# A change to a kernel

A Trainium2 kernel in Tile for eight cores. Each change is traced through the code before it is run; then its result is given, and at the end why.

## The inputs

From the reference program:

~~~python
kernel_name = 'mk_xattn_ffn_d1_seqx_r8_0e5efb'
~~~

The reference program's inputs, by name, type and shape, before any split over the cores:

~~~text
x: bfloat16 [16, 128, 256]
ctx_2048: bfloat16 [16, 128, 256]
mask_Bx1x2048_fk1: bfloat16 [16, 1, 256]
L0_xattn_Wq: bfloat16 [128, 128]
L0_xattn_bq: bfloat16 [128]
L0_xattn_Wk: bfloat16 [128, 128]
L0_xattn_bk: bfloat16 [128]
L0_xattn_Wv: bfloat16 [128, 128]
L0_xattn_bv: bfloat16 [128]
L0_ffn_w_norm: bfloat16 [256]
L0_ffn_w_gv: bfloat16 [2048, 256]
L0_ffn_w_out: bfloat16 [256, 1024]
~~~

## The kernel

This version passes the check below.

~~~python
import math
import concourse.bass as bass
import concourse.tile as tile
from concourse import mybir
from concourse.libnrt import PhysicalAddress
from concourse.replica_groups import get_dma_mask_from_physical
from concourse.masks import make_identity
BF = mybir.dt.bfloat16
F16 = mybir.dt.float16
F32 = mybir.dt.float32
ALU = mybir.AluOpType
ACTF = mybir.ActivationFunctionType
AX = mybir.AxisListType
CORES = ("core_a", "core_b", "hbm")
ALL = [list(range(8))]
EPS = 1e-5
MAGIC = 1536.0
NOK = 8 * 68 * 128 - 0.5
ISQ = 1.0 / math.sqrt(8.0)
def input_shard_spec():
    return {
        "x": (CORES, None, None),
        "ctx_2048": (CORES, None, None),
        "mask_Bx1x2048_fk1": (CORES, None, None),
        "L0_ffn_w_gv": (CORES, None),
        "L0_ffn_w_out": (None, CORES),
    }
def kernel(tc, ins, outs):
    nc = tc.nc
    out = outs[0]
    et = mybir.EngineType
    order = {et.PE, et.DVE, et.Activation, et.Pool, et.SP}
    with (
        tc.manual_schedule(engines=order),
        tc.sbuf_pool(name="const", bufs=1) as cp,
        tc.sbuf_pool(name="work", bufs=2) as wp,
        tc.sbuf_pool(name="exps", bufs=6) as ep,
        tc.psum_pool(name="pbig", bufs=2) as pb,
        tc.psum_pool(name="pmm", bufs=2) as pm,
        tc.psum_pool(name="pone", bufs=1) as p1,
    ):
        x_sb = cp.tile([128, 2, 256], BF, name="x_sb")
        c_sb = cp.tile([128, 2, 256], BF, name="c_sb")
        wq = cp.tile([128, 128], BF, name="wq")
        wk = cp.tile([128, 128], BF, name="wk")
        wv = cp.tile([128, 128], BF, name="wv")
        bq = cp.tile([128, 1], BF, name="bq")
        bk = cp.tile([128, 1], BF, name="bk")
        bv = cp.tile([128, 128], BF, name="bv")
        ms = cp.tile([128, 4], BF, name="ms")
        wn = cp.tile([128, 256], BF, name="wn")
        wgv = cp.tile([128, 2, 256], BF, name="wgv")
        wo = cp.tile([128, 2, 128], BF, name="wo")
        nc.scalar.preload_act_table_set("natural_log_exp_and_others")
        x_in = ins["x"][:, :, :].rearrange("b c t -> c b t")
        c_in = ins["ctx_2048"][:, :, :].rearrange("b c t -> c b t")
        dz = cp.tile([128, 128], BF, name="dz")
        nc.vector.memset(dz[:], 0.0)
        nc.sync.dma_start(out=x_sb[:, 0, :], in_=x_in[:, 0, :])
        nc.gpsimd.dma_start(out=c_sb[:, 0, :], in_=c_in[:, 0, :])
        nc.scalar.dma_start(out=wk[:], in_=ins["L0_xattn_Wk"][:, :])
        nc.sync.dma_start(out=wq[:], in_=ins["L0_xattn_Wq"][:, :])
        nc.scalar.dma_start(out=bk[:], in_=ins["L0_xattn_bk"][:].rearrange("(p o) -> p o", o=1))
        nc.sync.dma_start(out=bq[:], in_=ins["L0_xattn_bq"][:].rearrange("(p o) -> p o", o=1))
        nc.sync.dma_start(out=wgv[:], in_=ins["L0_ffn_w_gv"][:, :].rearrange("(k p) d -> p k d", p=128))
        nc.sync.dma_start(out=wo[:], in_=ins["L0_ffn_w_out"][:, :].rearrange("(k p) h -> p k h", p=128))
        nc.sync.dma_start(out=wv[:], in_=ins["L0_xattn_Wv"][:, :])
        nc.sync.dma_start(out=c_sb[:, 1, :], in_=c_in[:, 1, :])
        nc.sync.dma_start(out=ms[:], in_=ins["mask_Bx1x2048_fk1"][:, 0, :].rearrange("b (k p) -> p (b k)", p=128))
        nc.sync.dma_start(out=x_sb[:, 1, :], in_=x_in[:, 1, :])
        nc.sync.dma_start(out=wn[:], in_=ins["L0_ffn_w_norm"][:].partition_broadcast(128))
        nc.sync.dma_start(out=bv[:], in_=ins["L0_xattn_bv"][:].partition_broadcast(128))
        ident = cp.tile([128, 128], BF, name="ident")
        make_identity(nc, ident[:])
        pw = cp.tile([128, 4], F32, name="pw")
        nc.vector.memset(pw[:], -0.5)
        nc.vector.memset(pw[:, 1:2], 0.5)
        nc.vector.memset(pw[:, 2:3], -1.0)
        ones = cp.tile([128, 128], F32, name="ones")
        nc.vector.memset(ones[:], 2.0 ** -19)
        eps = cp.tile([128, 1], F32, name="eps")
        nc.vector.memset(eps[:], EPS)
        magic = cp.tile([128, 1], F32, name="magic")
        nc.vector.memset(magic[:], MAGIC)
        nmagic = cp.tile([128, 1], F32, name="nmagic")
        nc.vector.memset(nmagic[:], -MAGIC)
        kg = cp.tile([128, 2, 4, 256], F16, name="kg")
        wu = p1.tile([128, 512], F32, name="wu", tag="po")
        def warm(n):
            for _ in range(n):
                nc.tensor.matmul(wu[:, 0:128], dz[:], dz[:], start=True, stop=True)
        ones_bf = cp.tile([128, 128], BF, name="ones_bf")
        nc.gpsimd.memset(ones_bf[:], 1.0)
        nc.vector.memset(kg[:, 0], 0.0)
        ident16 = cp.tile([128, 128], F16, name="ident16")
        nc.vector.tensor_copy(ident16[:], ident[:])
        cen = cp.tile([128, 2, 258], F16, name="cen")
        nc.gpsimd.memset(cen[:], -1.0 / 256.0)
        for i in range(2):
            nc.gpsimd.tensor_scalar(cen[:, i, 128 * i : 128 * i + 128], ident[:], -1.0 / 256.0, None, ALU.add)
        nc.gpsimd.memset(cen[:, :, 256:257], 0.0)
        nc.gpsimd.memset(cen[:, :, 257:258], 1.0 / 256.0)
        mjf = cp.tile([128, 4], F32, name="mjf")
        nc.vector.reduce_sum(mjf[:], ident[:].rearrange("p (g j d) -> p j g d", g=4, j=4), axis=AX.XY)
        st = cp.tile([128, 2, 6], F32, name="st")
        mv = cp.tile([128, 2, 2], F32, name="mv")
        vps = cp.tile([128, 2], F32, name="vps")
        rst = cp.tile([128, 2], F32, name="rst")
        xn = cp.tile([128, 2, 256], F16, name="xn")
        wqT = cp.tile([128, 128], BF, name="wqT")
        wkT = cp.tile([128, 128], BF, name="wkT")
        wvT = cp.tile([128, 128], BF, name="wvT")
        def flip(w, wt, eng, pool=pm, tag="mm"):
            pt = pool.tile([128, 128], BF, name="pt", tag=tag)
            nc.tensor.transpose(pt[:], w[:], ident[:])
            if eng is nc.scalar:
                eng.copy(wt[:], pt[:])
            else:
                eng.tensor_copy(wt[:], pt[:])
        kf = cp.tile([128, 256], F16, name="kf")
        qm = cp.tile([128, 2, 4, 256], F16, name="qm")
        q_sb = cp.tile([128, 256], F16, name="q_sb")
        v_sb = cp.tile([128, 4, 16, 9], F16, name="v_sb")
        bq32 = cp.tile([128, 1], F32, name="bq32")
        bqj = cp.tile([128, 4], F32, name="bqj")
        bk32 = cp.tile([128, 1], F32, name="bk32")
        ms32 = cp.tile([128, 4], F32, name="ms32")
        cm = cp.tile([128, 4, 258], F16, name="cm")
        xhi = cp.tile([128, 2, 258], BF, name="xhi")
        xlo = cp.tile([128, 2, 258], BF, name="xlo")
        e16 = 16.0 * EPS / math.sqrt(1.0 + EPS)
        ehi = math.ldexp(round(math.ldexp(e16, 20)), -20)
        nc.vector.memset(xhi[:, :, 257:258], 0.0)
        nc.vector.memset(xlo[:, :, 257:258], 0.0)
        nc.vector.memset(xhi[:, :, 256:257], ehi)
        nc.vector.memset(xlo[:, :, 256:257], e16 - ehi)
        wall = cp.tile([128, 8, 512], BF, name="wall")
        wall2 = cp.tile([128, 8, 256], BF, name="wall2")
        mw = cp.tile([128, 2], F32, name="mw")
        mwe = cp.tile([128, 1], F32, name="mwe")
        wnf = cp.tile([128, 256], F32, name="wnf")
        wraw = cp.tile([128, 768], BF, name="wraw")
        wsum = cp.tile([128, 2], F32, name="wsum")
        wsall = cp.tile([128, 8, 2], F32, name="wsall")
        def k_mm(b, pool=pm, tag="mm"):
            pk = pool.tile([128, 256], F32, name="pk", tag=tag)
            nc.tensor.matmul(pk[:], wkT[:], c_sb[:, b, :], start=True, stop=True)
            return pk
        def q_mm(b, pool=pm, tag="mm"):
            pq = pool.tile([128, 256], F32, name="pq", tag=tag)
            nc.tensor.matmul(pq[:], wqT[:], xn[:, b, :], start=True, stop=True)
            return pq
        def gather(dst, src):
            with tc.collective(replica_groups=ALL, shared_outs=[dst], sems=1) as cc:
                (recv,) = cc.sems
                n = cc.remote_dma_broadcast_einops(dst, src, remote_sem=recv, repeat="R p f -> S p R f")
                cc.wait_inc(recv, n, acquire=[dst])
        def vprep_mm():
            pv = p1.tile([128, 4, 128], F32, name="pv", tag="px")
            for i in range(4):
                nc.tensor.matmul(pv[:, i, :], c_sb[:, i // 2, (i % 2) * 128 : (i % 2) * 128 + 128], wvT[:], start=True, stop=True)
            return pv
        def vprep_ev(pv):
            nc.vector.tensor_tensor(
                v_sb[:, :, :, 0:8], pv[:].rearrange("p i (h d) -> p i h d", h=16),
                ms32[:].unsqueeze(2).unsqueeze(3).broadcast_to([128, 4, 16, 8]), ALU.mult)
            nc.vector.tensor_copy(v_sb[:, :, :, 8], ms32[:].unsqueeze(2).broadcast_to([128, 4, 16]))
        def w_flip():
            pw6 = pm.tile([128, 6, 128], BF, name="pw6", tag="mm")
            for d in range(2):
                for k in range(2):
                    nc.tensor.transpose(pw6[:, 2 * d + k, :], wgv[:, k, d * 128 : d * 128 + 128], ident[:])
            for k in range(2):
                nc.tensor.transpose(pw6[:, 4 + k, :], wo[:, k, :], ident[:])
            return pw6
        thr = cp.tile([128, 2], F32, name="thr")
        nthr = cp.tile([128, 2], F32, name="nthr")
        wneg = cp.tile([128, 768], BF, name="wneg")
        wqt = cp.tile([128, 768], BF, name="wqt")
        def w_mean(pws):
            nc.tensor.matmul(pws[:], ones[:], wsall[:].rearrange("p r f -> p (r f)"), start=True, stop=True)
            tot = cp.tile([128, 2], F32, name="tot")
            nc.vector.reduce_sum(tot[:], pws[:].rearrange("p (r f) -> p f r", f=2), axis=AX.X)
            nc.vector.tensor_scalar(tot[:, 1:2], tot[:, 1:2], 2.0, None, ALU.mult)
            nc.vector.tensor_scalar(nthr[:], tot[:], EPS, -0.5, ALU.max, ALU.mult)
            nc.vector.tensor_scalar(thr[:], tot[:], EPS, 0.5, ALU.max, ALU.mult)
            nc.vector.tensor_scalar(mw[:], tot[:], EPS, None, ALU.max)
            nc.vector.tensor_scalar(mwe[:], tot[:, 0:1], EPS, EPS, ALU.max, ALU.mult)
        def w_quant(i):
            lo, hi = ((0, 512), (512, 768))[i]
            nc.vector.tensor_scalar(wneg[:, lo:hi], wraw[:, lo:hi], nthr[:, i : i + 1], -1.0, ALU.is_lt, ALU.mult)
            nc.vector.scalar_tensor_tensor(wqt[:, lo:hi], wraw[:, lo:hi], thr[:, i : i + 1], wneg[:, lo:hi], ALU.is_gt, ALU.add)
        def w_send(i):
            lo, hi = ((0, 512), (512, 768))[i]
            gather((wall, wall2)[i][:], wqt[:, lo:hi])
        okc = cp.tile([128, 68], BF, name="okc")
        okn = cp.tile([128, 1], F32, name="okn")
        okj = cp.tile([128, 68], F32, name="okj")
        flag = cp.tile([128, 1], mybir.dt.int32, name="flag")
        def check_den(b):
            r = rdens[b][:].rearrange("p t h -> p (t h)")
            c = okc[:, 32 * b : 32 * b + 32]
            lo = wp.tile([128, 32], BF, name="lo")
            nc.gpsimd.tensor_scalar(lo[:], r, 1e-35, None, ALU.is_ge)
            nc.gpsimd.tensor_scalar(c, r, 1e25, None, ALU.is_le)
            nc.gpsimd.tensor_tensor(c, c, lo[:], ALU.mult)
        def check_mask():
            one = cp.tile([128, 4], BF, name="one")
            nc.gpsimd.tensor_scalar(one[:], ms32[:], 1.0, None, ALU.is_equal)
            nc.gpsimd.tensor_scalar(okc[:, 64:68], ms32[:], 0.0, None, ALU.is_equal)
            nc.gpsimd.tensor_tensor(okc[:, 64:68], okc[:, 64:68], one[:], ALU.add)
        def check_mm(p):
            nc.tensor.matmul(p[:, 0:68], ones_bf[:], okc[:], start=True, stop=True)
            nc.scalar.activation(okj[:], p[:, 0:68], ACTF.Copy, accum_out=okn[:])
        rdens = {}
        o_all = [cp.tile([128, 8, 256], BF, name=f"o_all{b}") for b in range(2)]
        x1s = {}
        pos = {}
        es = {}
        def pv_mm(b, jp, gp, ks=(0, 1)):
            if b not in pos:
                pos[b] = p1.tile([128, 2, 16, 9], F32, name="po", tag="po")
            steps = [(k, gi, ji, t) for k in ks for gi in range(2) for ji in range(2) for t in range(2)]
            for k, gi, ji, t in steps:
                h = 4 * (2 * gp + gi) + 2 * jp + ji
                at_start = (k, gi, ji, t) == (0, 0, 0, 0) and jp + gp == 0
                at_end = (k, gi, ji, t) == (1, 1, 1, 1) and (jp, gp) == (1, 1 - b)
                nc.tensor.matmul(
                    pos[b][:, t, h, :], es[b, jp, gp, k][:, gi, ji, t * 128 : t * 128 + 128],
                    v_sb[:, 2 * b + k, h, :], start=at_start, stop=at_end)
        def pv_last(t, k):
            if k == 0:
                pool, tag = ((pm, "mm"), (pb, "big"))[t]
                pos["last", t] = pool.tile([128, 2, 2, 9], F32, name="pol", tag=tag)
            for gi in range(2):
                for ji in range(2):
                    e = es[1, 1, 1, 0][:, gi, ji, t * 128 : t * 128 + 128] if k == 0 else es["last", t][:, gi, ji, :]
                    nc.tensor.matmul(
                        pos["last", t][:, gi, ji, :], e, v_sb[:, 2 + k, 4 * (2 + gi) + 2 + ji, :],
                        start=(k + gi + ji == 0), stop=(k + gi + ji == 3))
        def x_center(b):
            m = mv[:, b, 0:1]
            nc.gpsimd.tensor_scalar(xhi[:, b, 0:256], x_sb[:, b, :], m, None, ALU.subtract)
        def x_mask(b):
            for i in (2 * b, 2 * b + 1):
                nc.vector.tensor_scalar(cm[:, i, :], cen[:, i % 2, :], ms32[:, i : i + 1], None, ALU.mult)
        def x_rest(b):
            m = mv[:, b, 0:1]
            nc.vector.scalar_tensor_tensor(xlo[:, b, 0:256], x_sb[:, b, :], m, xhi[:, b, 0:256], ALU.subtract, ALU.subtract)
        def x_add(b, parts=(0, 1, 2, 3)):
            if 0 in parts:
                x1s[b] = p1.tile([128, 258], F32, name="px", tag="px")
            px = x1s[b]
            for i, (w, r) in enumerate((
                    (ident, xhi[:, b, :]), (ident, xlo[:, b, :]), (bv, cm[:, 2 * b, :]), (bv, cm[:, 2 * b + 1, :]))):
                if i in parts:
                    nc.tensor.matmul(px[:], w[:], r, start=(i == 0), stop=False)
        def finish_attn(b):
            po = pos[b]
            rden = wp.tile([128, 2, 16], F32, name="rden")
            at = wp.tile([128, 2, 128], F16, name="at")
            rdens[b], ats[b] = rden, at
            a4 = at[:].rearrange("p t (h d) -> p t h d", h=16)
            parts = ([slice(0, 16)], [slice(0, 10), slice(12, 14)])[b]
            for hs in parts:
                nc.vector.reciprocal(rden[:, :, hs], po[:, :, hs, 8])
            for hs in parts:
                nc.vector.tensor_tensor(
                    a4[:, :, hs, :], po[:, :, hs, 0:8],
                    rden[:, :, hs].unsqueeze(3).broadcast_to([128, 2, hs.stop - hs.start, 8]), ALU.mult)
        def finish_last(t):
            pol, rden, at = pos["last", t], rdens[1], ats[1]
            r2 = rden[:, t].rearrange("p (g j) -> p g j", g=4)[:, 2:4, 2:4]
            nc.vector.reciprocal(r2, pol[:, :, :, 8])
            a4 = at[:, t].rearrange("p (g j d) -> p g j d", g=4, j=4)
            nc.vector.tensor_tensor(
                a4[:, 2:4, 2:4, :], pol[:, :, :, 0:8], r2.unsqueeze(3).broadcast_to([128, 2, 2, 8]), ALU.mult)
        def x1_mm(b):
            for t in range(2):
                nc.tensor.matmul(x1s[b][:], ats[b][:, t, :], cm[:, 2 * b + t, :], start=False, stop=(t == 1))
        ats = {}
        class Ffn:
            def __init__(self, b, tiles=None):
                self.b, self.p, self.g, self.vs = b, {}, {}, {}
                self.squared = False
                self.tiles = {} if tiles is None else tiles
            def t(self, shape, name, dt=F32):
                if name not in self.tiles:
                    self.tiles[name] = wp.tile(shape, dt, name=name)
                return self.tiles[name]
            def square_dve(self):
                px = x1s[self.b]
                st2 = self.t([128, 6], "st2")
                mv2 = self.t([128, 2], "mv2")
                nc.vector.bn_stats(st2[:], px[:, 0:256])
                nc.vector.bn_aggr(mv2[:], st2[:])
                self.z = self.t([128, 2], "z")
                nc.gpsimd.tensor_scalar(self.z[:, 0:1], mv2[:, 1:2], 1.0 + EPS, EPS * EPS, ALU.mult, ALU.add)
            def square_act(self):
                self.z = self.t([128, 2], "z")
                sq = self.t([128, 257], "sq")
                nc.scalar.activation(
                    sq[:], x1s[self.b][:, 0:257], ACTF.Square, scale=math.sqrt((1.0 + EPS) / 256.0), accum_out=self.z[:, 0:1])
                self.squared = True
            def stats(self, hooks=(lambda: None,) * 4):
                px = x1s[self.b]
                if not self.squared:
                    self.square_dve()
                self.si = self.t([128, 1], "si")
                nc.gpsimd.tensor_tensor(self.si[:], self.z[:, 0:1], pw[:, 1:2], ALU.pow)
                hooks[0]()
                xw = self.t([128, 256], "xw")
                nc.vector.tensor_tensor(xw[:], px[:, 0:256], wnf[:], ALU.mult)
                mx = self.t([128, 1], "mx")
                nc.vector.tensor_reduce(mx[:], xw[:], axis=AX.X, op=ALU.max, apply_absolute_value=True)
                hooks[1]()
                s = self.t([128, 1], "s")
                nc.vector.reciprocal(s[:], self.si[:])
                mh = self.t([128, 1], "mh")
                nc.vector.tensor_scalar(mh[:], mx[:], self.si[:], 1.0 / 127.0, ALU.max, ALU.mult)
                hooks[3]()
                ch = self.t([128, 1], "ch")
                nc.vector.reciprocal(ch[:], mh[:])
                sw = self.t([128, 1], "sw")
                nc.vector.tensor_scalar(sw[:], s[:], mwe[:], None, ALU.mult)
                self.q16 = self.t([128, 2, 128], "q16", F16)
                nc.vector.tensor_scalar(self.q16[:].rearrange("p a b -> p (a b)"), xw[:], ch[:], MAGIC, ALU.mult, ALU.add)
                self.a = self.t([128, 1], "a")
                nc.vector.tensor_scalar(self.a[:], mh[:], sw[:], None, ALU.mult)
                hooks[2]()
            def rs_(self):
                z = self.z
                nc.gpsimd.tensor_scalar(
                    z[:, 1:2], z[:, 0:1], 1.0 / (1.0 + EPS), EPS - EPS * EPS / (1.0 + EPS), ALU.mult, ALU.add)
                self.rs = self.t([128, 1], "rs")
                self.u = self.t([128, 1025], "u")
                nc.gpsimd.tensor_tensor(self.rs[:], z[:, 1:2], pw[:, 0:1], ALU.pow)
            def qflip_pe(self):
                self.pqt = pm.tile([128, 2, 128], F16, name="pqt", tag="mm")
                for d in range(2):
                    nc.tensor.transpose(self.pqt[:, d, :], self.q16[:, d, :], ident16[:])
            def qflip(self):
                self.qT = self.t([128, 2, 128], "qT", BF)
                nc.vector.tensor_scalar(self.qT[:], self.pqt[:], MAGIC, None, ALU.subtract)
            def scales(self, eng=nc.vector, steps=(0, 1, 2)):
                if 0 in steps:
                    self.rfs = self.t([128, 1], "rfs")
                    if eng is nc.vector:
                        nc.vector.reciprocal(self.rfs[:], self.a[:])
                    else:
                        eng.tensor_tensor(self.rfs[:], self.a[:], pw[:, 2:3], ALU.pow)
                if 1 in steps:
                    self.hm = self.t([128, 1], "hm")
                    eng.tensor_scalar(self.hm[:], self.a[:], mw[:, 1:2], None, ALU.mult)
                if 2 in steps:
                    eng.tensor_scalar(self.u[:, 1024:1025], self.rfs[:], EPS, None, ALU.mult)
            def base_(self, eng):
                px = x1s[self.b]
                r1 = self.t([128, 1], "r1")
                if eng is nc.scalar:
                    nc.scalar.activation(r1[:], self.rs[:], ACTF.Identity, bias=1.0, scale=1.0)
                else:
                    nc.vector.tensor_scalar(r1[:], self.rs[:], 1.0, None, ALU.add)
                nm = self.t([128, 1], "nm")
                if eng is nc.scalar:
                    nc.scalar.activation(nm[:], px[:, 257:258], ACTF.Identity, bias=mv[:, self.b, 0:1], scale=1.0)
                else:
                    nc.vector.tensor_scalar(nm[:], px[:, 257:258], mv[:, self.b, 0:1], None, ALU.add)
                self.base = self.t([128, 256], "base")
                if eng is nc.scalar:
                    nc.scalar.activation(self.base[:], px[:, 0:256], ACTF.Identity, bias=nm[:], scale=r1[:])
                else:
                    nc.vector.tensor_scalar(self.base[:], px[:, 0:256], r1[:], nm[:], ALU.mult, ALU.add)
            def gv(self, kind, n, pool, tag):
                p = pool.tile([128, 512], F32, name="pgv", tag=tag)
                self.p[kind, n] = p[:]
                r0 = 2 * n + 4 * (1 - kind)
                for d in range(2):
                    nc.tensor.matmul(
                        p[:].rearrange("p (r o) -> p r o", r=2), self.qT[:, d, :],
                        wall[:, r0 : r0 + 2, d * 256 : d * 256 + 256], start=(d == 0), stop=(d == 1))
            def gv_half(self, kind, n, h, pool, tag):
                self.p[kind, n, h] = pool.tile([128, 256], F32, name="pgh", tag=tag)[:]
                r = 2 * n + 4 * (1 - kind) + h
                for d in range(2):
                    nc.tensor.matmul(
                        self.p[kind, n, h], self.qT[:, d, :],
                        wall[:, r, d * 256 : d * 256 + 256], start=(d == 0), stop=(d == 1))
            def silu(self, n):
                self.g[n] = self.t([128, 512], f"g{n}")
                nc.scalar.activation(self.g[n][:], self.p[0, n], ACTF.Silu, scale=self.a[:])
            def silu_half(self, n, h):
                self.g[n] = self.t([128, 512], f"g{n}")
                nc.scalar.activation(self.g[n][:, 256 * h : 256 * h + 256], self.p[0, n, h], ACTF.Silu, scale=self.a[:])
            def gate(self, n, lo=0, hi=512):
                nc.vector.tensor_tensor(self.u[:, 512 * n + lo : 512 * n + hi], self.g[n][:, lo:hi], self.p[1, n][:, lo:hi], ALU.mult)
            def gate_copy(self, n):
                self.vs[n] = self.t([128, 512], f"vs{n}")
                nc.scalar.copy(self.vs[n][:], self.p[1, n])
            def gate_part(self, n, lo, hi, eng):
                eng.tensor_tensor(self.u[:, 512 * n + lo : 512 * n + hi], self.g[n][:, lo:hi], self.vs[n][:, lo:hi], ALU.mult)
            def uscale(self, between=lambda: None):
                self.muc = self.t([128, 1], "muc")
                mu = self.t([128, 1], "mu")
                nc.vector.tensor_reduce(mu[:], self.u[:], axis=AX.X, op=ALU.max, apply_absolute_value=True)
                between()
                nc.vector.tensor_scalar(self.muc[:], mu[:], 1.0 / 127.0, None, ALU.mult)
            def uinv(self, eng=nc.vector):
                self.cu = self.t([128, 1], "cu")
                if eng is nc.vector:
                    nc.vector.reciprocal(self.cu[:], self.muc[:])
                else:
                    eng.tensor_tensor(self.cu[:], self.muc[:], pw[:, 2:3], ALU.pow)
            def peek(self, ap):
                p = self.t([128, 1], "peek")
                nc.vector.tensor_copy(p[:], ap)
            def sfin(self, eng=nc.vector):
                self.sf = self.t([128, 1], "sf")
                eng.tensor_scalar(self.sf[:], self.muc[:], self.hm[:], None, ALU.mult)
            def uquant(self, lo, hi, eng):
                self.u16 = self.t([128, 1024], "u16", F16)
                src, dst = self.u[:, lo:hi], self.u16[:, lo:hi]
                if eng is nc.scalar:
                    nc.scalar.activation(dst, src, ACTF.Identity, bias=magic[:], scale=self.cu[:])
                else:
                    eng.tensor_scalar(dst, src, self.cu[:], MAGIC, ALU.mult, ALU.add)
            def uflip_pe(self, n, pool, tag):
                self.put = self.put if n else {}
                put = pool.tile([128, 4, 128], F16, name="put", tag=tag)
                for i in range(4):
                    nc.tensor.transpose(put[:, i, :], self.u16[:, 512 * n + 128 * i : 512 * n + 128 * i + 128], ident16[:])
                self.put[n] = put
            def uflip(self, n, eng):
                self.uT = self.t([128, 8, 128], "uT", BF)
                if eng is nc.scalar:
                    nc.scalar.activation(self.uT[:, 4 * n : 4 * n + 4], self.put[n][:], ACTF.Identity, bias=nmagic[:], scale=1.0)
                else:
                    nc.vector.tensor_scalar(self.uT[:, 4 * n : 4 * n + 4], self.put[n][:], MAGIC, None, ALU.subtract)
            def final_pe(self, places):
                w = 256 // len(places)
                self.pf = [pool.tile([128, w], F32, name="pf", tag=tag) for pool, tag in places]
                for n0 in (0, 4):
                    for i, pf in enumerate(self.pf):
                        for n in range(n0, n0 + 4):
                            nc.tensor.matmul(pf[:], self.uT[:, n, :], wall2[:, n, i * w : i * w + w], start=(n == 0), stop=(n == 7))
            def final(self):
                self.ob = self.t([128, 256], "ob", BF)
                w = 256 // len(self.pf)
                for i, pf in enumerate(self.pf):
                    c = slice(i * w, i * w + w)
                    nc.vector.scalar_tensor_tensor(self.ob[:, c], pf[:], self.sf[:], self.base[:, c], ALU.mult, ALU.add)
        def unit(b, jp, gp, k):
            ps = pb.tile([128, 2, 2, 256], F32, name="ps", tag="big")
            for gi in range(2):
                nc.tensor.matmul(
                    ps[:, gi], kg[:, b, 2 * gp + gi, k * 128 : k * 128 + 128],
                    qm[:, b, 2 * jp : 2 * jp + 2, :], start=True, stop=True)
            if (b, jp, gp, k) == (1, 1, 1, 1):
                for t in range(2):
                    e = ep.tile([128, 2, 2, 128], BF, name="el", tag="e")
                    nc.scalar.activation(e[:], ps[:, :, :, t * 128 : t * 128 + 128], ACTF.Exp, scale=ISQ)
                    es["last", t] = e
                return
            e = ep.tile([128, 2, 2, 256], BF, name="e", tag="e")
            nc.scalar.activation(e[:], ps[:], ACTF.Exp, scale=ISQ)
            es[b, jp, gp, k] = e
        def first_unit(between):
            e = ep.tile([128, 2, 2, 256], BF, name="e", tag="e")
            for ji, (pool, tag) in enumerate(((pb, "big"), (p1, "po"))):
                ps = pool.tile([128, 2, 256], F32, name="ps1", tag=tag)
                for g in range(2):
                    nc.tensor.matmul(ps[:, g], kg[:, 0, g, 0:128], qm[:, 0, ji, :], start=True, stop=True)
                nc.scalar.activation(e[:, :, ji, :], ps[:], ACTF.Exp, scale=ISQ)
                if ji == 0:
                    between()
            es[0, 0, 0, 0] = e
        def ln_stats(b, between=lambda: None):
            nc.vector.bn_stats(st[:, b, :], x_sb[:, b, :])
            between()
            nc.vector.bn_aggr(mv[:, b, :], st[:, b, :])
            if b == 0:
                nc.scalar.activation(vps[:, 0:1], mv[:, 0, 1:2], ACTF.Ln, bias=eps[:])
                warm(21)
                flip(wk, wkT, nc.scalar)
                warm(2)
                nc.scalar.activation(rst[:, 0:1], vps[:, 0:1], ACTF.Exp, scale=-0.5)
                return
            nc.vector.tensor_scalar(vps[:, b : b + 1], mv[:, b, 1:2], EPS, None, ALU.add)
        ln_stats(0)
        nc.vector.tensor_copy(bk32[:], bk[:])
        nc.vector.tensor_scalar(xn[:, 0, :], x_sb[:, 0, :], mv[:, 0, 0:1], rst[:, 0:1], ALU.subtract, ALU.mult)
        nc.vector.tensor_copy(bq32[:], bq[:])
        nc.gpsimd.tensor_tensor(bqj[:], mjf[:], bq32[:].broadcast_to([128, 4]), ALU.mult)
        flip(wq, wqT, nc.scalar)
        warm(1)
        pk = k_mm(0)
        pk2 = k_mm(0, pb, "big")
        pq, pq2 = q_mm(0), q_mm(0, pb, "big")
        def k_group(g, eng):
            r = slice(32 * g, 32 * g + 32)
            if eng is nc.scalar:
                eng.activation(kg[r, 0, g, :], pk2[r, :], ACTF.Identity, bias=bk32[r, :], scale=1.0)
            else:
                eng.tensor_scalar(kg[r, 0, g, :], pk[r, :], bk32[r, :], None, ALU.add)
        k_group(0, nc.scalar)
        k_group(1, nc.vector)
        nc.vector.tensor_scalar(qm[:, 0, 0, :], pq[:], bq32[:], mjf[:, 0:1], ALU.add, ALU.mult)
        nc.scalar.activation(qm[:, 0, 1, :], pq2[:], ACTF.Identity, bias=bqj[:, 1:2], scale=mjf[:, 1:2])
        wabs = cp.tile([128, 6, 128], BF, name="wabs")
        i16 = mybir.dt.int16
        nc.vector.tensor_scalar(
            wabs[:, 0:4, :].bitcast(i16), wgv[:].rearrange("p a (b c) -> p (a b) c", c=128).bitcast(i16), 0x7FFF, None, ALU.bitwise_and)
        nc.vector.tensor_scalar(wabs[:, 4:6, :].bitcast(i16), wo[:].bitcast(i16), 0x7FFF, None, ALU.bitwise_and)
        nc.gpsimd.memset(kg[:, 1], 0.0)
        warm(5)
        first_unit(lambda: flip(wv, wvT, nc.vector, p1, "px"))
        k_group(2, nc.vector)
        unit(0, 0, 0, 1)
        pw2 = p1.tile([128, 2], F32, name="pw2", tag="px")
        for i in range(6):
            nc.tensor.matmul(
                pw2[:, i // 4 : i // 4 + 1], wabs[:, i, :], ones_bf[:, 0:1], start=(i in (0, 4)), stop=(i in (3, 5)))
        k_group(3, nc.vector)
        ln_stats(1, lambda: nc.vector.tensor_copy(wsum[:], pw2[:]))
        gather(wsall[:], wsum[:])
        unit(0, 0, 1, 0)
        pv = vprep_mm()
        nc.gpsimd.tensor_tensor(rst[:, 1:2], vps[:, 1:2], pw[:, 0:1], ALU.pow)
        for j in (2, 3):
            nc.vector.tensor_scalar(qm[:, 0, j, :], pq[:], bq32[:], mjf[:, j : j + 1], ALU.add, ALU.mult)
        nc.vector.tensor_copy(ms32[:], ms[:])
        nc.vector.tensor_scalar(xn[:, 1, :], x_sb[:, 1, :], mv[:, 1, 0:1], rst[:, 1:2], ALU.subtract, ALU.mult)
        pw6 = w_flip()
        x_center(0)
        unit(0, 0, 1, 1)
        pk1 = k_mm(1)
        nc.vector.tensor_scalar(kf[:], pk1[:], bk32[:], None, ALU.add)
        for g in range(4):
            r = slice(32 * g, 32 * g + 32)
            nc.gpsimd.tensor_copy(kg[r, 1, g, :], kf[r, :])
        nc.gpsimd.tensor_scalar(wnf[:], wn[:], 1.0 / EPS, None, ALU.mult)
        vprep_ev(pv)
        unit(0, 1, 0, 0)
        pws = pm.tile([128, 16], F32, name="pws", tag="mm")
        pq1 = q_mm(1)
        nc.vector.tensor_scalar(q_sb[:], pq1[:], bq32[:], None, ALU.add)
        nc.vector.tensor_copy(wraw[:], pw6[:].rearrange("p a b -> p (a b)"))
        for j in range(2):
            nc.vector.tensor_scalar(qm[:, 1, j, :], q_sb[:], mjf[:, j : j + 1], None, ALU.mult)
        unit(0, 1, 0, 1)
        pv_mm(0, 0, 0)
        x_rest(0)
        unit(0, 1, 1, 0)
        pv_mm(0, 0, 1)
        unit(0, 1, 1, 1)
        w_mean(pws)
        w_quant(0)
        x_center(1)
        w_send(0)
        x_mask(0)
        x_add(0, (0,))
        for j in (2, 3):
            nc.vector.tensor_scalar(qm[:, 1, j, :], q_sb[:], mjf[:, j : j + 1], None, ALU.mult)
        unit(1, 0, 0, 0)
        pv_mm(0, 1, 0)
        unit(1, 0, 0, 1)
        pv_mm(0, 1, 1)
        finish_attn(0)
        w_quant(1)
        x_mask(1)
        unit(1, 0, 1, 0)
        x_add(0, (1, 2))
        unit(1, 0, 1, 1)
        x_add(0, (3,))
        x1_mm(0)
        f0, f1 = Ffn(0), Ffn(1)
        f0.stats((lambda: None, lambda: x_rest(1), lambda: None, lambda: None))
        f0.rs_()
        check_mask()
        check_den(0)
        f0.base_(nc.vector)
        unit(1, 1, 0, 0)
        pv_mm(1, 0, 0)
        unit(1, 1, 0, 1)
        pv_mm(1, 0, 1)
        unit(1, 1, 1, 0)
        w_send(1)
        unit(1, 1, 1, 1)
        f0.qflip_pe()
        f0.qflip()
        pv_mm(1, 1, 0)
        finish_attn(1)
        pv_last(0, 0)
        pv_last(1, 0)
        x_add(1, (0, 1))
        pv_last(0, 1)
        finish_last(0)
        x_add(1, (2, 3))
        pv_last(1, 1)
        finish_last(1)
        f0.gv(0, 0, pm, "mm")
        x1_mm(1)
        nc.scalar.preload_act_table_set("silu_and_others")
        f1.square_act()
        f0.silu(0)
        f0.gv(1, 0, pb, "big")
        f0.gate_copy(0)
        f0.gv(0, 1, pb, "big")
        f0.silu(1)
        f0.gv(1, 1, pm, "mm")
        f1.stats((
            lambda: (f0.scales(steps=(0,)), f1.rs_(), f0.gate_part(0, 0, 512, nc.gpsimd)),
            lambda: None,
            lambda: f0.scales(steps=(2,)),
            lambda: None))
        f0.gate(1, 0, 320)
        f1.base_(nc.scalar)
        wu = p1.tile([128, 512], F32, name="wu2", tag="po")
        warm(14)
        f1.qflip_pe()
        f1.qflip()
        f0.gate(1, 320, 512)
        f1.gv(0, 0, pb, "big")
        f1.silu(0)
        f1.gv_half(0, 1, 0, pb, "big")
        f1.silu_half(1, 0)
        f1.gv(1, 0, pm, "mm")
        f1.gv_half(0, 1, 1, p1, "px")
        f1.silu_half(1, 1)
        f1.scales(nc.gpsimd, (0, 2))
        check_den(1)
        f1.gv(1, 1, pm, "mm")
        f0.uscale(lambda: f1.peek(f1.g[0][:, 0:1]))
        f1.peek(f1.u[:, 1024:1025])
        f0.uinv()
        f1.gate(0)
        f0.uquant(0, 256, nc.gpsimd)
        f0.uquant(256, 512, nc.scalar)
        f0.uquant(512, 768, nc.gpsimd)
        f0.uquant(768, 1024, nc.scalar)
        f0.scales(nc.gpsimd, (1,))
        f1.scales(nc.gpsimd, (1,))
        f0.sfin(nc.gpsimd)
        f1.gate(1)
        warm(12)
        f0.uflip_pe(0, pm, "mm")
        f0.uflip(0, nc.scalar)
        warm(4)
        f0.uflip_pe(1, pb, "big")
        f0.uflip(1, nc.scalar)
        warm(4)
        check_mm(wu)
        f0.final_pe([(pm, "mm")])
        f1.uscale()
        f1.uinv()
        f1.uquant(0, 512, nc.vector)
        f1.uquant(512, 1024, nc.scalar)
        f0.final()
        f1.uflip_pe(0, pb, "big")
        f1.uflip_pe(1, pm, "mm")
        f1.uflip(0, nc.vector)
        f1.uflip(1, nc.scalar)
        f1.sfin()
        f1.final_pe([(pb, "big"), (pm, "mm")])
        f1.final()
        def slow_attn(b, mrow):
            pk = k_mm(b)
            k32 = wp.tile([128, 256], F32, name="k32")
            nc.vector.tensor_scalar(k32[:], pk[:], bk32[:], None, ALU.add)
            pq = q_mm(b)
            q32 = wp.tile([128, 256], F32, name="q32")
            nc.vector.tensor_scalar(q32[:], pq[:], bq32[:], None, ALU.add)
            pv = pm.tile([128, 2, 128], F32, name="pv", tag="mm")
            for i in range(2):
                nc.tensor.matmul(pv[:, i, :], c_sb[:, b, i * 128 : i * 128 + 128], wvT[:], start=True, stop=False)
                nc.tensor.matmul(pv[:, i, :], ones_bf[0:1, :], bv[0:1, :], start=False, stop=True)
            v32 = wp.tile([128, 2, 128], F32, name="v32")
            nc.vector.tensor_copy(v32[:], pv[:])
            pms = pm.tile([128, 256], F32, name="pms", tag="mm")
            nc.tensor.matmul(pms[:], ones_bf[0:1, :], mrow[0:1, b, :], start=True, stop=True)
            m2 = wp.tile([128, 2, 256], F32, name="m2")
            neg = wp.tile([128, 2, 256], F32, name="neg")
            for t in range(2):
                nc.vector.tensor_scalar(m2[:, t, :], pms[:], ms32[:, 2 * b + t : 2 * b + t + 1], None, ALU.mult)
                nc.vector.tensor_scalar(neg[:, t, :], m2[:, t, :], -1.0, 1e6, ALU.add, ALU.mult)
            at = wp.tile([128, 2, 128], F16, name="at")
            for h in range(16):
                qh = wp.tile([128, 256], F32, name="qh")
                nc.vector.tensor_scalar(qh[:], q32[:], hind[:, h : h + 1], None, ALU.mult)
                for t in range(2):
                    pd = pm.tile([128, 256], F32, name="pd", tag="mm")
                    nc.tensor.matmul(pd[:], qh[:, t * 128 : t * 128 + 128], k32[:], start=True, stop=True)
                    d = wp.tile([128, 256], F32, name="d")
                    nc.vector.scalar_tensor_tensor(d[:], pd[:], ISQ, m2[:, t, :], ALU.mult, ALU.mult)
                    nc.vector.tensor_tensor(d[:], d[:], neg[:, t, :], ALU.add)
                    nmax = wp.tile([128, 1], F32, name="nmax")
                    nc.vector.tensor_reduce(nmax[:], d[:], axis=AX.X, op=ALU.max)
                    nc.vector.tensor_scalar(nmax[:], nmax[:], -1.0, None, ALU.mult)
                    ex = wp.tile([128, 256], F32, name="ex")
                    den = wp.tile([128, 1], F32, name="den")
                    nc.scalar.activation(ex[:], d[:], ACTF.Exp, bias=nmax[:], accum_out=den[:])
                    nc.vector.tensor_tensor(ex[:], ex[:], m2[:, t, :], ALU.mult)
                    nc.vector.reciprocal(den[:], den[:])
                    pe = pm.tile([128, 2, 128], F32, name="pe", tag="mm")
                    for k in range(2):
                        nc.tensor.transpose(pe[:, k, :], ex[:, k * 128 : k * 128 + 128], ident32[:])
                    eT = wp.tile([128, 2, 128], F32, name="eT")
                    nc.vector.tensor_copy(eT[:], pe[:])
                    pa = pm.tile([128, 8], F32, name="pa", tag="mm")
                    for k in range(2):
                        nc.tensor.matmul(pa[:], eT[:, k, :], v32[:, k, 8 * h : 8 * h + 8], start=(k == 0), stop=(k == 1))
                    nc.vector.tensor_scalar(at[:, t, 8 * h : 8 * h + 8], pa[:], den[:], None, ALU.mult)
            x_add(b, (0, 1))
            for t in range(2):
                nc.tensor.matmul(x1s[b][:], at[:, t, :], cen[:, t, :], start=False, stop=(t == 1))
        okall = cp.tile([128, 8, 1], F32, name="okall")
        with tc.collective(replica_groups=ALL, shared_outs=[o_all[0][:], o_all[1][:], okall[:]], sems=3) as cc:
            n_ok = cc.remote_dma_broadcast_einops(okall[:], okn[:], remote_sem=cc.sems[2], repeat="R p f -> S p R f")
            for arm in tc.SwitchCoreId([et.Pool, et.SP], n=128):
                me = int(arm) % 128
                chip = [PhysicalAddress.from_phys(me - me % 8 + p, node_id=arm.node_id_4) for p in range(8)]
                rank = arm.logical % 8
                (root,) = [pa for pa in chip if pa.to_logical() == arm.logical - rank]
                for b, f in enumerate((f0, f1)):
                    cc.remote_dma(
                        o_all[b][:, rank, :], f.ob[:], remote_sem=cc.sems[b], pid=root.pnc, routing_id=root.rid,
                        dma_engine_mask=get_dma_mask_from_physical(me, root.phys))
                    if rank == 0:
                        n = sum(get_dma_mask_from_physical(pa.phys, me).bit_count() for pa in chip)
                        cc.wait_inc(cc.sems[b], n, acquire=[o_all[b][:]])
                        nc.sync.dma_start(out=out[:, :, :].rearrange("(r b) c t -> b c r t", b=2)[b], in_=o_all[b][:])
            cc.wait_inc(cc.sems[2], n_ok, acquire=[okall[:]])
        oksum = cp.tile([128, 1], F32, name="oksum")
        nc.vector.reduce_sum(oksum[:], okall[:].rearrange("p r f -> p (r f)"), axis=AX.X)
        nc.vector.tensor_scalar(flag[:], oksum[:], NOK, None, ALU.is_lt)
        bad = nc.values_load(flag[0:1, 0:1], min_val=0, max_val=1)
        o_slow = [cp.tile([128, 8, 256], BF, name=f"o_slow{b}") for b in range(2)]
        with tc.If(bad, preferred_fallthrough_block=False):
            mrow = cp.tile([1, 2, 256], BF, name="mrow")
            nc.sync.dma_start(out=mrow[:], in_=ins["mask_Bx1x2048_fk1"][:, :, :].rearrange("b o t -> o b t"))
            hind = cp.tile([128, 16], F32, name="hind")
            nc.vector.reduce_sum(hind[:], ident[:].rearrange("p (h d) -> p h d", h=16), axis=AX.X)
            ident32 = cp.tile([128, 128], F32, name="ident32")
            nc.vector.tensor_copy(ident32[:], ident[:])
            for b, f in enumerate((f0, f1)):
                slow_attn(b, mrow)
                s = Ffn(b, f.tiles)
                s.stats()
                s.rs_()
                s.base_(nc.vector)
                s.qflip_pe()
                s.qflip()
                s.scales()
                for n in range(2):
                    s.gv(0, n, pm, "mm")
                    s.gv(1, n, pm, "mm")
                    s.silu(n)
                    s.gate(n)
                s.uscale()
                s.uinv()
                for n in range(2):
                    s.uquant(512 * n, 512 * n + 512, nc.vector)
                    s.uflip_pe(n, pm, "mm")
                    s.uflip(n, nc.vector)
                s.sfin()
                s.final_pe([(pm, "mm")])
                s.final()
                gather(o_slow[b][:], s.ob[:])
                nc.sync.dma_start(out=out[:, :, :].rearrange("(r b) c t -> b c r t", b=2)[b], in_=o_slow[b][:])
~~~

## The check

Each version is built for the chip and then run in the instruction-level simulator with its race detector on. The run must end, and the outputs must be finite and agree with the reference within bounds. A version can fail by a data race, a semaphore race, a deadlock, NaN or inf, wrong values, a read of memory that it has not written, or a refusal by the build. The simulator fills memory that was never written with NaN and refuses most reads of bytes that still belong to an earlier tile. Tile gives a tile its slot at its first write; tiles of one tag take their slots in the order in which the code first writes them, while other ready work may be reordered; a deadlock over slots is found when the kernel is built.

## Change 1, to the kernel above

~~~diff
--- before.py
+++ after.py
@@ -186,9 +186,11 @@
             nc.vector.tensor_scalar(thr[:], tot[:], EPS, 0.5, ALU.max, ALU.mult)
             nc.vector.tensor_scalar(mw[:], tot[:], EPS, None, ALU.max)
             nc.vector.tensor_scalar(mwe[:], tot[:, 0:1], EPS, EPS, ALU.max, ALU.mult)
+        def w_negative(i):
+            lo, hi = ((0, 512), (512, 768))[i]
+            nc.vector.tensor_scalar(wneg[:, lo:hi], wraw[:, lo:hi], nthr[:, i : i + 1], -1.0, ALU.is_lt, ALU.mult)
         def w_quant(i):
             lo, hi = ((0, 512), (512, 768))[i]
-            nc.vector.tensor_scalar(wneg[:, lo:hi], wraw[:, lo:hi], nthr[:, i : i + 1], -1.0, ALU.is_lt, ALU.mult)
             nc.vector.scalar_tensor_tensor(wqt[:, lo:hi], wraw[:, lo:hi], thr[:, i : i + 1], wneg[:, lo:hi], ALU.is_gt, ALU.add)
         def w_send(i):
             lo, hi = ((0, 512), (512, 768))[i]
@@ -318,7 +320,7 @@
                 nc.vector.reciprocal(s[:], self.si[:])
                 mh = self.t([128, 1], "mh")
                 nc.vector.tensor_scalar(mh[:], mx[:], self.si[:], 1.0 / 127.0, ALU.max, ALU.mult)
-                hooks[3]()
+                hooks[2]()
                 ch = self.t([128, 1], "ch")
                 nc.vector.reciprocal(ch[:], mh[:])
                 sw = self.t([128, 1], "sw")
@@ -327,7 +329,7 @@
                 nc.vector.tensor_scalar(self.q16[:].rearrange("p a b -> p (a b)"), xw[:], ch[:], MAGIC, ALU.mult, ALU.add)
                 self.a = self.t([128, 1], "a")
                 nc.vector.tensor_scalar(self.a[:], mh[:], sw[:], None, ALU.mult)
-                hooks[2]()
+                hooks[3]()
             def rs_(self):
                 z = self.z
                 nc.gpsimd.tensor_scalar(
@@ -554,6 +556,7 @@
         pv_mm(0, 0, 1)
         unit(0, 1, 1, 1)
         w_mean(pws)
+        w_negative(0)
         w_quant(0)
         x_center(1)
         w_send(0)
@@ -566,7 +569,6 @@
         unit(1, 0, 0, 1)
         pv_mm(0, 1, 1)
         finish_attn(0)
-        w_quant(1)
         x_mask(1)
         unit(1, 0, 1, 0)
         x_add(0, (1, 2))
@@ -574,7 +576,7 @@
         x_add(0, (3,))
         x1_mm(0)
         f0, f1 = Ffn(0), Ffn(1)
-        f0.stats((lambda: None, lambda: x_rest(1), lambda: None, lambda: None))
+        f0.stats((lambda: None, lambda: x_rest(1), lambda: w_negative(1), lambda: w_quant(1)))
         f0.rs_()
         check_mask()
         check_den(0)
~~~

### Trace

1. The hunks in order.
 - Hunk 1: `w_quant` loses its `wneg` line, which becomes `w_negative(i)`. Buffers: `wneg`, `wraw`, `nthr`, `thr`, `wqt`; columns 0:512 for i=0, 512:768 for i=1.
 - Hunks 2 and 3: in `Ffn.stats`, `hooks[2]` moves to after `mh`, and `hooks[3]` to after `a`.
 - Hunk 4: `w_negative(0)` is added before `w_quant(0)`.
 - Hunk 5: `w_quant(1)` is removed before `x_mask(1)`.
 - Hunk 6: `f0.stats` gets `w_negative(1)` in slot 2 and `w_quant(1)` in slot 3. No pool tag, semaphore or PSUM tile changes.

2. i=0. The order is `w_mean(pws)`, which writes `nthr`, `thr`, `mw`, `mwe`; then `w_negative(0)` writes `wneg[:, 0:512]`; then `w_quant(0)` reads it and writes `wqt[:, 0:512]`. These are the same two vector instructions in the same sequence as before. `w_send(0)` still follows.

3. i=1: is `wneg[:, 512:768]` written before it is read? `f0.stats` calls the slots in the order 0, 1, 2, 3 under the new placement: slot 0 after `si`, slot 1 after `mx`, slot 2 after `mh`, slot 3 after `a`. So `w_negative(1)` comes first, and `ch`, `sw`, `q16`, `a` lie between it and `w_quant(1)`. Had the slots kept their old places, slot 3 would have run first; the swap of the two calls is what makes the order right. The Trainium skill's VectorE page warns that its drain makes no same-engine read-after-write safe; here the dependency is on tracked tile bytes, so Tile orders it, and four vector instructions stand between as well.

4. Is `wqt[:, 512:768]` complete before it is sent? `w_send(1)` is traced after `unit(1, 1, 1, 0)`, well after `f0.stats` returns. `gather` names `wqt[:, lo:hi]` as its source, so the write precedes the send. Does the send of columns 0:512 conflict with the later write? 512:768 is disjoint from it.

5. Could the later position close a cycle? `w_quant(1)` on the vector queue now stands behind `s`, which reads `si`, made on gpsimd from `z`. `z` stands behind `x_center(1)` in the gpsimd order and, if its instructions sit there, `w_send(0)`. `w_send(0)` needs `w_quant(0)`, which is earlier on the vector queue on every core. `px` needs `x_add(0, (3,))` and `x1_mm(0)`, which need `cm` and `ats[0]`, both earlier vector work. None of them needs `wqt[:, 512:768]` or `wall2`. `wall2` is first read in `f0.final_pe`, after `w_send(1)`. The chain runs one way.

6. `f1.stats` shares the moved slots. Its slot 2 is `f0.scales(steps=(2,))`, now issued after `mh` instead of after `a`. It reads `f0.rfs`, written by `f0.scales(steps=(0,))` in slot 0 of the same call, and writes `f0.u[:, 1024:1025]`, whose tile was made in `f0.rs_()`. The Python attributes exist at that moment. Gpsimd's `gate_part(0, 0, 512, ...)` writes columns 0:512 only, and the first read of column 1024 is `f0.uscale`, later. Slot 3 there is empty.

7. The slow path calls `s.stats()` with four empty lambdas, so indices 0 to 3 are valid and nothing changes.

8. Operands: `tensor_scalar` and `scalar_tensor_tensor` keep their SBUF operands, all starting at partition 0, so the different-quadrant hazard on the VectorE page does not arise. No tile is added, so the first-write order of the `wp` tags (`mh`, `ch`, `sw`, `q16`, `a`) is as before. `thr`, `nthr` and `wraw` have no later writer, so their values survive to the moved reads.

9. Weighing: no fault was found. The riskiest new access is the read of `wneg[:, 512:768]` in slot 3, closed by `hooks[2]()` now standing before `hooks[3]()`. The arithmetic is the same, so the outputs should agree; the forecast is a pass.

Verdict before the run: it passes the check (chance of passing: 96 in 100).

### Result

The version passed the check.

## Why change 1 passed

A near version read memory that it had not written, or went out of bounds:

~~~text
concourse.bass_interp.WorkerFailure: Worker process crashed during simulation: 1 (exit code 1), 2 (exit code 1), 5 (exit code 1)
Worker 1 raised RuntimeError: Attempt to read data for sbuf tensor wneg_208 (id: 59) accessed memory that's uninitialized
(The other workers' errors are in this exception's `raised`, and on stderr.)
~~~

From that version to this one:

~~~diff
--- before.py
+++ after.py
@@ -321,5 +321,5 @@
                 mh = self.t([128, 1], "mh")
                 nc.vector.tensor_scalar(mh[:], mx[:], self.si[:], 1.0 / 127.0, ALU.max, ALU.mult)
-                hooks[3]()
+                hooks[2]()
                 ch = self.t([128, 1], "ch")
                 nc.vector.reciprocal(ch[:], mh[:])
@@ -330,5 +330,5 @@
                 self.a = self.t([128, 1], "a")
                 nc.vector.tensor_scalar(self.a[:], mh[:], sw[:], None, ALU.mult)
-                hooks[2]()
+                hooks[3]()
             def rs_(self):
                 z = self.z
~~~

The place most likely to break is `wneg[:, 512:768]`. After the change `w_negative(1)` writes it from one hook of `f0.stats` and `w_quant(1)` reads it, through `scalar_tensor_tensor`, from another, so the order of the two calls inside `stats` decides whether the bytes exist. The tuple puts `w_negative(1)` at index 2 and `w_quant(1)` at index 3. What keeps it right is `hooks[2]()` standing after `mh` and `hooks[3]()` after `self.a`.

The near version differs only in those two lines: `hooks[3]()` came first. There `w_quant(1)` was issued before `w_negative(1)`, and nothing else writes those columns; `w_negative(0)` covers 0:512 only. The simulator stopped with "Attempt to read data for sbuf tensor wneg_208 (id: 59) accessed memory that's uninitialized". The message names the tensor but not the columns; by the code they are 512:768.

The rule comes from the code and the check: dependencies follow the order in which accesses are traced, so a read issued before its only writer gets no edge to it, and the simulator refuses a vector instruction's read of unwritten memory. In the kernel before the change both instructions stood together in `w_quant`, write first.

On a chip. No chip run of this version is shown, and a pass in the simulator leaves that open.

The trace in hindsight. Step 3 decided it: it ran the hooks in order and said that with the old places "slot 3 would have run first", which the near version's message bears out. Step 6 rightly checked that `f1.stats`, which shares the moved slots, still has `rfs` and `u` before `f0.scales(steps=(2,))`.

Step 3's count holds too: four vector instructions, the `ch` reciprocal, `sw`, the `q16` line and `a`, stand between the two calls. 

Step 5's "if its instructions sit there" leaves the queue position of `w_send(0)` open; the pass settles that no deadlock arises from the later `w_quant(1)`.

To carry over. When one function is split into a writer and a reader passed as separate callbacks, list the order in which the callee invokes the callbacks, not their order in the tuple, and check that every column range is written before its first read.
